# A change to a kernel

A Trainium2 kernel in raw Bass. Each change is traced through the code before it is run; then its result is given, and at the end why.

## The inputs

The reference program's inputs, by name, type and shape:

~~~text
x: float32 [6250, 256]
src: int32 [100000]
dst: int32 [100000]
L0_gnn_W1: float32 [256, 512]
L0_gnn_b1: float32 [512]
L0_gnn_W2: float32 [512, 256]
L0_gnn_b2: float32 [256]
L0_ffn_Wr: float32 [256, 8]
L0_ffn_br: float32 [8]
L0_ffn_W1: float32 [8, 256, 256]
L0_ffn_b1: float32 [8, 256]
L0_ffn_g1: float32 [8, 256]
L0_ffn_be1: float32 [8, 256]
L0_ffn_m1: float32 [8, 256]
L0_ffn_v1: float32 [8, 256]
L0_ffn_W2: float32 [8, 256, 256]
L0_ffn_b2: float32 [8, 256]
L0_ffn_g2: float32 [8, 256]
L0_ffn_be2: float32 [8, 256]
L0_ffn_m2: float32 [8, 256]
L0_ffn_v2: float32 [8, 256]
L0_ffn_Wo: float32 [8, 256, 256]
L0_ffn_bo: float32 [8, 256]
~~~

## The kernel

This version passes the check below. Parts that the changes do not touch are left out, as marked.

~~~python
import itertools
from contextlib import ExitStack
import concourse.bass as bass
from concourse import mybir
F32 = mybir.dt.float32
F16 = mybir.dt.float16
I32 = mybir.dt.int32
ALU = mybir.AluOpType
ACT = mybir.ActivationFunctionType
AX = mybir.AxisListType
ENG = mybir.EngineType
P = 128
N = 6250
D = 256
KD = D // P
HID = 512
KH = HID // P
E_EDGES = 100000
EX = 8
BINS = -(-N // P)
LAST = N - (BINS - 1) * P
NPAD = BINS * P
EP, EF = 125, 800
# ... lines 24 to 59 stand in the diff
                places[PLACES[min(n, 5)][i % 5]].append(done + i)
# ... lines 61 to 73 stand in the diff
def halves_of(x):
    return nhalf(x // EX)
def bins_of(g, half):
    return range(2 * half, min(2 * half + 2, GS[g]))
# ... lines 78 to 84 stand in the diff
                users.append(("L", x - 1, 0))
            if at == 4 and x and halves_of(x - 1) == 2:
                users.append(("L", x - 1, 1))
            users += [("E", p) for p in places[at]]
    return users
BITS = 13
MASK = (1 << BITS) - 1
KEYBASE = 0x20000000
# ... lines 93 to 97 left out
def build(nc, x, src, dst, gW1, gb1, gW2, gb2, Wr, br, bn, W1, W2, Wo, bo, out):
    xn_dram = nc.dram_tensor("xn_hilo", (NPAD, 2 * D), F16, kind="Internal").ap()
    x_dram = nc.dram_tensor("x_whole_bins", (NPAD, D), F32, kind="Internal").ap()
    with ExitStack() as ctx:
# ... lines 102 to 108 left out
        accf = acc[:].rearrange("p b d -> p (b d)")
        wsp = [sb(f"wsplit{l}", [P, EX, KD, 2, D], F16) for l in range(3)]
        wrs = sb("wrs", [P, KD, 2, EX], F16)
        gbuf = sb("gbuf", [P, SLOTS, 2 * D], F16)
        onehot = sb("onehot", [P, SLOTS, P], F16)
# ... lines 114 to 117 left out
        bofs = sb("bofs", [1, CHUNKS, RW], I32)
# ... lines 119 to 128 left out
        xt = sb("xt", [P, 2, GT, D], F32)
# ... lines 130 to 134 left out
        h2 = sb("h2", [P, 2, 2, KD, GT * P], F16)
# ... lines 136 to 177 left out
        sm = sb("sm", [BINS, 16], F32)
        smi = sb("smi", [BINS, 8], I32)
# ... lines 180 to 182 left out
        bbc = sb("bbc", [BINS, P], F32)
        dbc = sb("dbc", [BINS, P], F32)
# ... lines 185 to 189 left out
        nst = onehot[:].rearrange("p e n -> p (e n)")[:, 0:4 * 2 * D].rearrange("p (s d) -> p s d", s=4)
        dsg = hs[:].rearrange("p a d -> p (a d)")[:, 0:7 * P].rearrange("p (j q) -> p j q", q=P)
        keyf = [zz[:, i].rearrange("p h n -> p (h n)") for i in range(2)]
        keyi = [k.bitcast(I32) for k in keyf]
        edges = h1[:].rearrange("p a b k n -> p (a b k n)").bitcast(I32)[:, 0:2 * EF].rearrange("p (s n) -> p s n", s=2)
# ... lines 195 to 205 stand in the diff
        srcs = yt32[:, 1024:1024 + NENT]
        h132 = h1[:].rearrange("p a b k n -> p (a b k n)").bitcast(F32)
        Pm = [h132[:, i * NENT:i * NENT + 2 * RE] for i in range(2)]
        PmA = junk[:].bitcast(F32)[:, 0:NBLK * SLOTS]
        xt32 = xt[:].rearrange("p a t d -> p (a t d)")
# ... lines 211 to 217 left out
        PA = ps("PA", [P, 2, 512])
        PB = ps("PB", [P, 2, 512])
        PT = ps("PT", [P, 2, 512])
        PN = ps("PN", [P, 2, D])
        PL = ps("PL", [P, 2, D])
        SHARED = (PN, PL, PT[:, 1, :].rearrange("p (a d) -> p a d", a=2))
        PQ = PT[:, 0, :]
        PQk = PQ.rearrange("p (k n) -> p k n", k=KD)
        s = {n: sem(n) for n in (
            "edges_in", "x_in", "gnnw_in", "small_in", "consts", "keys", "sorted_step", "turned", "diag",
            "srcf_ready", "counted", "xT_done", "xT_sb", "x_summed", "sum_done", "nmean_ready", "x_squared", "var_ready", "xsd_ready",
            "xrs_ready", "x_stored", "proj_done", "acc_set", "xnhi_ready", "xnd_done", "wd_done", "xnlo_ready", "wlo_dve", "nst_stored0", "nst_stored1",
            "nst_stored2", "nst_stored3", "whi_ready", "wlo_ready",
            "prep_pe", "prep_dve", "prep_act", "firsts", "first_ready", "prep_own", "bn_sqrt", "sched_dve", "sched_pe", "b12_ready",
            "oh_ready", "select", "own", "nmr_ready", "max_ready", "bo_split", "ent_done", "acc_done",
# ... lines 233 to 237 left out
        gat = [sem(f"gathered{i}") for i in range(SLOTS)]
        plan = entry_plan()
        users = bank_users(plan)
        place_of = {u: i for i, u in enumerate(users)}
        third = {}
        for st in range(EX * G):
# ... lines 244 to 277 left out
        def place_by_pe(n):
            return sum(by_pe(i) for i in range(n + 1))
        def place_by_dve(n):
            return n + 1 - place_by_pe(n)
        def rest(n):
            i = place_by_pe(n) - 1
            return PA[:, i % 2, :].rearrange("p (a d) -> p a d", a=2)
        def twos(n):
            return range(2 * n, min(2 * n + 2, BINS))
        def bank(user):
            return SHARED[place_of[user] % len(SHARED)]
        turn_at = []
        block = ctx.enter_context(nc.Block())
        NW = 3 * EX + 1
        def piece(n):
# ... lines 293 to 298 left out
        def _(sp):
# ... lines 300 to 324 left out
            def load_weights(pieces):
                for n in pieces:
                    w, width, _, _ = piece(n)
# ... lines 328 to 330 left out
                    elif place(n) >= 4 and old is None:
                        sp.wait_ge(s["sched_pe"], 6 + NBLK)
# ... lines 333 to 352 left out
            def load_x(g):
                _, b = nc.values_load_multi_w_load_instructions(
                    ordi[0:1, FIRST[g]:FIRST[g + 1]], engines=[ENG.SP], min_val=0, max_val=BINS - 1,
                    skip_runtime_bounds_check_because=IN_RANGE)
                for i in range(GS[g]):
                    sp.dma_start(xt[:, g % 2, i, :], x_dram[bass.ds(b[i] * P, P), :]).then_inc(s[f"xt_in{g % 2}"], 16)
            def store(g):
                _, b = nc.values_load_multi_w_load_instructions(
                    ordi[0:1, FIRST[g]:FIRST[g + 1]], engines=[ENG.SP], min_val=0, max_val=BINS - 1,
                    skip_runtime_bounds_check_because=IN_RANGE)
                sp.wait_ge(s["y3_added"], all_thirds(EX * g + EX - 1))
                for i in range(GS[g]):
                    sp.dma_start(out[bass.ds(b[i] * P, P), :], xt[:, g % 2, i, :]).then_inc(s[f"out{g % 2}"], 16)
# ... lines 366 to 376 left out
        def _(pool):
            c = [0]
            def step(ins):
                c[0] += 1
                ins.then_inc(s["consts"], 1)
            pool.memset(acc[:, BINS - 1, :], 0.0).then_inc(s["mem0"], 1)
            step(pool.memset(ident[:], 0.0))
            step(pool.iota(pidx[:], pattern=[[0, 1]], base=0, channel_multiplier=1))
            step(pool.iota(iri[:], pattern=[[1, P]], base=0, channel_multiplier=0))
            step(pool.iota(pcoli[:], pattern=[[1, NBLK]], base=0, channel_multiplier=NBLK))
            step(pool.memset(ones[:], 1.0))
            step(pool.memset(epsln[:], EPS_LN))
# ... lines 389 to 405 stand in the diff
            step(pool.memset(negd[:], -1.0 / D))
            step(pool.tensor_scalar(cmat[:], ident[:], -1.0 / D, None, ALU.add))
            split = [0]
            def bias(ins):
                split[0] += 1
                ins.then_inc(s["bo_split"], 1)
# ... lines 412 to 424 left out
            for k in range(NENT):
                if k == TK_SLOT or k == SLOTS:
                    pool.wait_ge(s["ord_ready"], 1)
                if k >= SLOTS and k % 2 == 0:
                    pool.wait_ge(s["ent_done"], k // 2 - RING + 1)
                pool.indirect_dma_start(gbuf[:, k % SLOTS, :], None, xn_dram,
                                        bass.IndirectOffsetOnAxis(dsti[:, k:k + 1], 0)).then_inc(gat[k % SLOTS], 16)
        @block.scalar
        def _(act):
# ... lines 434 to 448 left out
            def prep(ins):
                ins.then_inc(s["prep_act"], 1)
# ... lines 451 to 472 left out
            def weight_high(n):
                _, width, hi, _ = piece(n)
                act.wait_ge(wst_in[place(n)], 16 * uses(n))
                nc.scalar.activation(hi, stage(n)[:, :, 0:width], ACT.Copy, scale=WS).then_inc(s["whi_ready"], 1)
            def weight_low(n):
                _, width, _, lo = piece(n)
# ... lines 479 to 491 left out
            nc.scalar.activation(nmean[:, 0:2 * XHALF], PL[:, 0, 0:2 * XHALF], ACT.Copy).then_inc(s["nmean_ready"], 1)
# ... lines 493 to 502 left out
            nc.scalar.activation(b12[:], PL[:, 0, :], ACT.Copy).then_inc(s["b12_ready"], 1)
# ... lines 504 to 548 left out
            def deviation(g):
                act.wait_ge(s["var_ready"], g + 1)
                nc.scalar.activation(sd[:, 0:GS[g]], mv[:, 0:GS[g], 1], ACT.Sqrt, bias=epsln[:]).then_inc(s["sd_ready"], 1)
# ... lines 552 to 584 left out
            def weights_T(g):
                act.wait_ge(s["wT_done"], g + 1)
                nc.scalar.activation(wT[:, 0:GS[g] * P], PQ[0:3 * EX, 0:GS[g] * P], ACT.Copy).then_inc(s["wT_sb"], 1)
# ... lines 588 to 635 left out
        def _(dve):
# ... lines 637 to 639 left out
            def partition_signs():
                dve.wait_ge(s["consts"], 2)
                V.tensor_scalar(gray[:, 0:1], pidx[:], 1, None, ALU.logical_shift_right).then_inc(s["diag"], 1)
# ... lines 643 to 650 left out
                V.tensor_scalar(sgn[:], gray[:, 2:10], -2.0, 1.0, ALU.mult, ALU.add).then_inc(s["diag"], 1)
                dve.wait_ge(s["diag"], 11)
                dve.wait_ge(s["consts"], 11)
                for j in range(7):
                    V.tensor_scalar(dsg[:, j, :], ident[:], sgn[:, 1 + j:2 + j], None, ALU.mult).then_inc(s["diag"], 1)
# ... lines 656 to 664 left out
            def batch_norm():
                np_ = [0]
                def own(ins, wait=True):
                    np_[0] += 1
                    ins.then_inc(s["prep_own"], 1)
# ... lines 670 to 679 left out
                for l in range(2):
                    V.tensor_tensor(prw[:, l, 3, :], prw[:, l, 3, :], prm[:, 5 * l + 2, :], ALU.add).then_inc(s["prep_dve"], 1)
# ... lines 682 to 700 left out
            def schedule():
                nS = [0]
                def st(ins, wait=True):
                    nS[0] += 1
                    ins.then_inc(s["sched_dve"], 1)
                    if wait:
# ... lines 707 to 716 stand in the diff
                st(V.tensor_tensor(sm[:, 3:4], sm[:, 2:3], sm[:, 1:2], ALU.subtract))
                st(V.scalar_tensor_tensor(out=sm[:, 5:6], in0=sm[:, 3:4], scalar=64.0, in1=bcol[0:BINS, :],
                                          op0=ALU.mult, op1=ALU.add))
                st(V.tensor_scalar(mb[:], ones[0:BINS, 0:BINS], sm[:, 5:6], None, ALU.mult))
                assert nS[0] == SCHED_B
                yield
                dve.wait_ge(s["sched_pe"], 2)
                st(V.tensor_scalar(Lm[:], PL[0:BINS, 0, 0:BINS], sm[:, 5:6], None, ALU.is_gt))
                yield
                dve.wait_ge(s["sched_pe"], 3)
                st(V.tensor_copy(sm[:, 6:8], PL[0:BINS, 1, 0:2]))
                st(V.tensor_tensor(sm[:, 8:9], sm[:, 6:7], sm[:, 3:4], ALU.add), False)
                st(V.tensor_tensor(sm[:, 9:10], sm[:, 1:2], sm[:, 6:7], ALU.subtract), False)
# ... lines 730 to 748 stand in the diff
                st(V.tensor_copy(ordi[0:1, 0:BINS], PL[0:1, 0, 0:BINS]))
                V.tensor_tensor(PmA.rearrange("p (b n) -> p b n", n=SLOTS),
                                tk[:, 0:SLOTS].unsqueeze(1).broadcast_to([P, NBLK, SLOTS]),
                                pcol[:].unsqueeze(2).broadcast_to([P, NBLK, SLOTS]),
# ... lines 753 to 764 left out
            for level in range(1, 11):
                m = 1 << level
                width = -(-EF // m) * m
                if level == 10:
                    V.tensor_scalar(keyf[1 - cur[0]], keyf[cur[0]], sgn[:, 0:1], None, ALU.mult).then_inc(s["sorted_step"], 1)
# ... lines 770 to 781 left out
            for j in range(1, 8):
# ... lines 783 to 808 left out
                V.tensor_copy(khalf[:], PB[:, 0, :]).then_inc(s["sorted_step"], 1)
                cnt_[0] += 1
                dve.wait_ge(s["sorted_step"], cnt_[0])
# ... lines 812 to 818 stand in the diff
                        halves(keyf[cur[0]], keyf[1 - cur[0]], SW, 1 << d, False)
                    cur[0] = 1 - cur[0]
# ... lines 821 to 828 left out
            turn_at.append(cnt_[0])
            assert cur[0] == SORTED_IN
# ... lines 831 to 838 stand in the diff
            dve.wait_ge(s["sched_pe"], 6)
            V.tensor_copy(pat[:, 0:SLOTS], PL[:, 1, 0:SLOTS]).then_inc(s["firsts"], 1)
            dve.wait_ge(s["firsts"], 2)
            V.tensor_scalar(dsti[:, 0:SLOTS], pati[:, 0:SLOTS], MASK, None, ALU.bitwise_and).then_inc(s["firsts"], 1)
            dve.wait_ge(s["firsts"], 3)
            V.tensor_scalar(dsti[:, 0:SLOTS], dsti[:, 0:SLOTS], N - 1, None, ALU.min).then_inc(s["first_ready"], 1)
            first_columns = slice(0, SLOTS)
            V.tensor_scalar(srcs[:, first_columns].bitcast(I32), pati[:, first_columns], BITS, MASK,
                            ALU.logical_shift_right, ALU.bitwise_and).then_inc(s["firsts"], 1)
            dve.wait_ge(s["firsts"], 4)
            V.tensor_copy(srcs[:, first_columns], srcs[:, first_columns].bitcast(I32)).then_inc(s["firsts"], 1)
            dve.wait_ge(s["firsts"], 5)
            V.scalar_tensor_tensor(out=srel[:, first_columns], in0=bk[:, first_columns], scalar=-float(P),
                                   in1=srcs[:, first_columns], op0=ALU.mult, op1=ALU.add).then_inc(s["firsts"], 1)
            for blk in range(2, NBLK):
                dve.wait_ge(s["sched_pe"], 6 + blk - 1)
                V.tensor_scalar(Pm[blk % 2], tk[:, SLOTS:], pcol[:, blk:blk + 1], None,
                                ALU.is_equal).then_inc(s["select"], 1)
                if blk == 3:
# ... lines 858 to 865 stand in the diff
            dve.wait_ge(s["select"], NBLK + 2)
            V.tensor_scalar(dsti[:, SLOTS:], pati[:, SLOTS:], MASK, None, ALU.bitwise_and).then_inc(s["select"], 1)
            dve.wait_ge(s["select"], NBLK + 3)
            V.tensor_scalar(dsti[:, SLOTS:], dsti[:, SLOTS:], N - 1, None, ALU.min).then_inc(s["ord_ready"], 1)
            def other_rows():
                V.tensor_scalar(srcs[:, SLOTS:].bitcast(I32), pati[:, SLOTS:], BITS, MASK, ALU.logical_shift_right,
                                ALU.bitwise_and).then_inc(s["select"], 1)
                dve.wait_ge(s["select"], NBLK + 4)
                V.tensor_copy(srcs[:, SLOTS:], srcs[:, SLOTS:].bitcast(I32)).then_inc(s["select"], 1)
                dve.wait_ge(s["select"], NBLK + 5)
                V.scalar_tensor_tensor(out=srel[:, SLOTS:], in0=bk[:, SLOTS:], scalar=-float(P), in1=srcs[:, SLOTS:],
                                       op0=ALU.mult, op1=ALU.add).then_inc(s["select"], 1)
                dve.wait_ge(s["select"], NBLK + 6)
            regs = [None]
            def load_bins(c):
                _, regs[0] = nc.values_load_multi_w_load_instructions(
# ... lines 882 to 899 stand in the diff
                ins.then_inc(s["own"], 1)
                count[0] = count[0] + 1
                if wait:
                    dve.wait_ge(s["own"], count[0])
            def x_and_bias(g, half):
                n, par = len(bins_of(g, half)), g % 2
                if half == 0:
                    dve.wait_ge(s[f"xt_in{par}"], loads_upto(g))
                to = xt[:, par, 2 * half:2 * half + n, :]
                V.tensor_tensor(to, to, b12[:].unsqueeze(1).broadcast_to([P, n, D]), ALU.add).then_inc(s["xb_ready"], 1)
            def rows_add(g, half):
                first, n = FIRST[g] + 2 * half, len(bins_of(g, half))
# ... lines 912 to 918 stand in the diff
                    ins = V.tensor_tensor(to, to, accf[:, bass.ds(b[i] * D, D)], ALU.add)
                ins.then_inc(s["x2_ready"], 1)
            def statistics(g, half):
                dve.wait_ge(s["x2_ready"], halves_upto(g, half))
                for i in bins_of(g, half):
                    own(V.bn_stats(stat[:, i, :], xt[:, g % 2, i, :]), i == GS[g] - 1)
# ... lines 925 to 927 left out
                for i in range(GS[g]):
                    ins = V.bn_aggr(mv[:, i, :], stat[:, i, :])
                ins.then_inc(s["var_ready"], 1)
            def shift(g):
                T = GS[g]
                dve.wait_ge(s["sd_ready"], g + 1)
                own(V.reciprocal(rstd[:, 0:T], sd[:, 0:T]))
                V.scalar_tensor_tensor(out=nmr[:, 0:T], in0=mv[:, 0:T, 0], scalar=-1.0, in1=rstd[:, 0:T],
                                       op0=ALU.mult, op1=ALU.mult).then_inc(s["nmr_ready"], 1)
            def y_low(g, half):
                w = len(bins_of(g, half)) * P
                at_ = slice(2 * half * P, 2 * half * P + w)
# ... lines 940 to 942 left out
            def maxima(g):
                T = GS[g]
# ... lines 945 to 949 left out
                V.tensor_scalar(nmx[:, 0:T], mx[:, 0:T], -1.0, None, ALU.mult).then_inc(s["max_ready"], 1)
            def router(g):
                T = GS[g]
                dve.wait_ge(s["ex_ready"], FIRST[g + 1])
# ... lines 954 to 956 left out
            def router_parts(g):
                T = GS[g]
# ... lines 959 to 966 left out
            def biases(g, half):
                n, par = len(bins_of(g, half)), g % 2
                dve.wait_ge(s["bo_done"], halves_upto(g, half))
                dve.wait_ge(s["y3_added"], third[EX * g, half])
                to = xt[:, par, 2 * half:2 * half + n, :].rearrange("p t d -> p (t d)")
                V.tensor_tensor(to, to, PQ[:, 0:n * D], ALU.add).then_inc(s["bo_added"], 1)
# ... lines 973 to 982 left out
            def weigh(x, half):
                g, e = divmod(x, EX)
                T, par = GS[g], g % 2
                if half >= halves_of(x):
                    return
                dve.wait_ge(s["l3_done"], third[x, half])
# ... lines 989 to 991 left out
                    dve.wait_ge(s["own"], own_at[g])
                else:
                    dve.wait_ge(s["y3_added"], third[x - 1, half])
                for i in range(2 * half, min(2 * half + 2, T)):
                    ins = V.scalar_tensor_tensor(out=xt[:, par, i, :], in0=bank(("L", x, half))[:, i % 2, :],
                                                 scalar=w64[:, par, i, e:e + 1],
                                                 in1=xt[:, par, i, :], op0=ALU.mult, op1=ALU.add)
                ins.then_inc(s["y3_added"], 1)
            def weight_low(n):
                _, width, hi, lo = piece(n)
                dve.wait_ge(s["whi_ready"], n + 1)
                V.scalar_tensor_tensor(out=lo, in0=stage(n)[:, :, 0:width], scalar=WS, in1=hi, op0=ALU.mult,
                                       op1=ALU.subtract).then_inc(s["wlo_dve"], 1)
# ... lines 1005 to 1012 stand in the diff
                        onehots(RING + q)
                if p < len(by_dve):
                    weight_low(by_dve[p])
                if p == PRO_AT["bias"]:
                    for half in range(nhalf(0)):
                        x_and_bias(0, half)
                if p == PRO_AT["rows"]:
                    for half in range(nhalf(0)):
                        rows_add(0, half)
                        statistics(0, half)
                if p == PRO_AT["shift"]:
                    shift(0)
# ... lines 1025 to 1031 stand in the diff
            for x in range(EX * G):
                g, e = divmod(x, EX)
# ... lines 1034 to 1040 stand in the diff
                    y_low(g + 1, 0)
                if after and e == 7:
                    maxima(g + 1)
# ... lines 1044 to 1050 stand in the diff
                    shift(g + 1)
                if after and e == BIAS_AT:
                    x_and_bias(g + 1, 0)
# ... lines 1054 to 1060 stand in the diff
                    statistics(g + 1, 0)
# ... lines 1062 to 1068 stand in the diff
                    y_low(g + 1, 1)
                if e == 0:
# ... lines 1071 to 1074 left out
                if two and e == BIAS_AT:
                    x_and_bias(g + 1, 1)
# ... lines 1077 to 1083 stand in the diff
            for half in range(2):
                weigh(EX * G - 1, half)
        @block.tensor
        def _(pe):
            T_ = nc.tensor
            pa, pb = [x_[:].rearrange("p a n -> p (a n)") for x_ in (PA, PB)]
# ... lines 1090 to 1107 left out
            def prep():
# ... lines 1109 to 1123 left out
                T_.matmul(PL[:, 1, 0:EX], ones[0:1, :], br1[:], start=True, stop=True).then_inc(s["prep_pe"], 1)
# ... lines 1125 to 1169 left out
            def weights_rest(pieces):
                for n in pieces:
                    _, width, hi, _ = piece(n)
# ... lines 1173 to 1176 left out
                    T_.matmul(rest(n)[:, :, 0:width], nid[:], hi, start=False, stop=True).then_inc(s["wd_done"], 1)
# ... lines 1178 to 1189 left out
            for j in range(1, 8):
# ... lines 1191 to 1202 left out
                if j == 5:
                    pe.wait_ge(s["sched_dve"], SCHED_B)
                    T_.matmul(PL[0:BINS, 0, 0:BINS], mb[:], ident[0:BINS, 0:BINS], start=True,
                              stop=True).then_inc(s["sched_pe"], 1)
                rows_rest(XN_AT.get((j, "A"), ()))
# ... lines 1208 to 1224 stand in the diff
                    pe.wait_ge(s["sorted_step"], at(next(turn)))
                    for b in range(4 * hf, 4 * hf + 4):
                        last = T_.transpose(pb[:, b * P:(b + 1) * P], keyf[cur][:, b * P:(b + 1) * P], ident[:])
# ... lines 1228 to 1237 left out
                if j == 4:
# ... lines 1239 to 1241 left out
                    T_.matmul(PL[0:BINS, 0, 1:2], cnt[:, 1:BINS + 1], ones[:, 0:1], start=True,
                              stop=True).then_inc(s["sched_pe"], 1)
                if j == 5:
                    pe.wait_ge(s["sched_dve"], SCHED_B + 1)
                    T_.matmul(PL[0:BINS, 1, 0:2], Lm[:], sm[:, 3:5], start=True, stop=True).then_inc(s["sched_pe"], 1)
                rows_rest(XN_AT.get((j, "B"), ()))
            in_pairs = [n for n in range(NW) if by_pe(n)]
# ... lines 1249 to 1255 stand in the diff
                                 PmA[:, blk * SLOTS:(blk + 1) * SLOTS], start=i == 0, stop=i == NBLK - 1)
            last.then_inc(s["sched_pe"], 1)
            for blk in range(NBLK):
                pe.wait_ge(s["select"], blk + 1)
                for i in range(2):
                    last = T_.matmul(PT[:, i, 0:RE], keyf[SORTED_IN][:, blk * P:(blk + 1) * P],
                                     Pm[blk % 2][:, i * RE:(i + 1) * RE], start=blk == 0, stop=blk == NBLK - 1)
                last.then_inc(s["sched_pe"], 1)
            def evicted(user):
                at_ = place_of[user]
                if at_ < len(SHARED):
# ... lines 1267 to 1287 stand in the diff
                if g and not half:
                    pe.wait_ge(s["bo_added"], halves_upto(g, -1))
# ... lines 1290 to 1292 left out
                for i in bins_of(g, half):
# ... lines 1294 to 1332 left out
            def L2(x, h):
# ... lines 1334 to 1341 left out
                for k in range(KD):
                    for wp, yp in PASSES:
                        last = T_.matmul(PB[:, h, 0:w], wsp[1][:, e, k, wp, h * P:(h + 1) * P],
                                         h1[:, e % 2, yp, k, 0:w], start=n == 0, stop=n == 5)
                        n += 1
                last.then_inc(s["l2_done"], 1)
            def L3(x, half):
                g, e = divmod(x, EX)
                if half >= halves_of(x):
                    return
                pe.wait_ge(s["z2_ready"], 2 * x + 2)
                pe.wait_ge(s["lo2_ready"], 2 * x + 2)
                evicted(("L", x, half))
                to = bank(("L", x, half))
                for i in range(2 * half, min(2 * half + 2, GS[g])):
                    n = 0
                    for k in range(KD):
                        for wp, yp in PASSES:
                            last = T_.matmul(to[:, i % 2, :], h2[:, e % 2, yp, k, i * P:(i + 1) * P],
# ... lines 1361 to 1372 stand in the diff
            L1(0, 0)
            L1(0, 1)
            for x in range(EX * G):
                g, e = divmod(x, EX)
                after = g + 1 < G
# ... lines 1378 to 1412 left out
            for half in range(2):
# ... lines 1414 to 1420 stand in the diff
W_SORT = 4
# ... lines 1422 to 1424 left out
SCHED_B = 11
SCHED_M = SCHED_B + 9
SCHED_T = SCHED_M + 5
# ... lines 1428 to 1432 left out
def shares(table):
    at, first = {}, 0
# ... lines 1435 to 1437 left out
    return at, first
XN_AT, xn_all = shares([(3, "A", 1), (3, "B", 4), (4, "A", 1), (4, "B", 4), (5, "A", 2), (5, "B", 3),
                        (6, "A", 1), (6, "S", 2), (6, "B", 4), (7, "A", 3)])
assert xn_all == TWOS
WARM_GAP = 10
# ... lines 1443 to 1450 stand in the diff
    from concourse import mybir as _mybir
    from concourse.bass_utils import run_bass_kernel_spmd as _run
# ... lines 1453 to 1465 left out
~~~

## The check

Each version is built for the chip and then run in the instruction-level simulator with its race detector on. The run must end, and the outputs must be finite and agree with the reference within bounds. A version can fail by a data race, a semaphore race, a deadlock, NaN or inf, wrong values, a read of memory that it has not written, or a refusal by the build. The simulator fills memory that was never written with NaN and refuses most reads of bytes that still belong to an earlier tile.

## Change 1, to the kernel above

~~~diff
--- before.py
+++ after.py
@@ -24,36 +24,36 @@
 EDGE_ROWS = [(0, 112), (112, 13)]
 SW = 1024
 NBLK = SW // P
-TILES = -(-E_EDGES // P)
-BOUND = TILES + BINS - 1
+UNIT = 2 * P
+UNITS = -(-E_EDGES // UNIT)
+BOUND = UNITS + BINS - 1
 GT = 4
 GS = [1, 2, 3, 3] + [GT] * 7 + [3] * 4
 G = len(GS)
 FIRST = [sum(GS[:g]) for g in range(G + 1)]
-NENT = BOUND
-NPAIR = NENT // 2
-HE = NENT // 2
 EPC = 10
-CHUNKS = NENT // EPC
+CHUNKS = -(-BOUND // EPC)
+NU = EPC * CHUNKS
+NENT = 2 * NU
 RW = 12
-assert FIRST[G] == BINS and NENT % 2 == 0 and NENT == EPC * CHUNKS
+assert FIRST[G] == BINS and NU <= 512
 SLOTS = 18
 RING = SLOTS // 2
 TK_SLOT = (SLOTS * D - NENT) // D
 RE = (NENT - SLOTS) // 2
 def need(bins):
     return BOUND * bins // BINS
-def pairs_upto(bins):
-    return -(-need(bins) // 2)
-def pairs_for(g):
-    return pairs_upto(FIRST[g + 1])
+def units_upto(bins):
+    return NU if bins == BINS else need(bins)
+def units_for(g):
+    return units_upto(FIRST[g + 1])
 def entry_plan():
-    done = PRO_PAIRS
+    done = PRO_UNITS
     plan = []
     for g in range(G):
         for e in range(EX):
-            goal, left = (pairs_for(g + 1), DUE - e) if e < DUE and g + 1 < G else \
-                (pairs_for(g + 2), EX + DUE - e) if e >= DUE and g + 2 < G else (done, 1)
+            goal, left = (units_for(g + 1), DUE - e) if e < DUE and g + 1 < G else \
+                (units_for(g + 2), EX + DUE - e) if e >= DUE and g + 2 < G else (done, 1)
             n = -(-max(goal - done, 0) // left)
             places = [[] for _ in range(5)]
             for i in range(n):
@@ -61,13 +61,13 @@
             done += n
             plan.append([sorted(p) for p in places])
     flat = [p for step in plan for place in step for p in place]
-    order = iter(range(PRO_PAIRS, done))
+    order = iter(range(PRO_UNITS, done))
     plan = [[[next(order) for _ in place] for place in step] for step in plan]
     for g in range(1, G):
         if nhalf(g) == 2:
             x = EX * (g - 1) + DUE - 1
-            assert sum(len(p) for step in plan[:x] for p in step) + PRO_PAIRS >= pairs_upto(FIRST[g] + 2)
-    assert nhalf(0) == 1 and done == NPAIR and len(flat) == NPAIR - PRO_PAIRS
+            assert sum(len(p) for step in plan[:x] for p in step) + PRO_UNITS >= units_upto(FIRST[g] + 2)
+    assert nhalf(0) == 1 and done == NU and len(flat) == NU - PRO_UNITS
     return plan
 def nhalf(g):
     return 2 if GS[g] > 2 else 1
@@ -78,7 +78,7 @@
 def halves_upto(g, half):
     return sum(nhalf(i) for i in range(g)) + half + 1
 def bank_users(plan):
-    users = [("E", p) for p in range(PRO_PAIRS)]
+    users = [("E", p) for p in range(PRO_UNITS)]
     for x, places in enumerate(plan + [[[]] * 5]):
         for at in range(5):
             if at == 2 and x:
@@ -195,11 +195,12 @@
         cbi = nst[:, 0, 0:2 * (BINS + 1)].bitcast(I32)
         cbf = nst[:, 1, 0:2 * (BINS + 1)].bitcast(F32)
         gb32 = gbuf[:].rearrange("p s d -> p (s d)").bitcast(F32)
-        iotk = gb32[:, 0:NENT]
+        iotu = gb32[:, 0:NU]
+        tu = gb32[:, NU:2 * NU]
+        Mm = gb32[:, 2 * NU:3 * NU]
         tk = gb32[:, SLOTS * D - NENT:SLOTS * D]
-        Mm = gb32[:, 2 * NENT:3 * NENT]
         bk = hT[:].rearrange("p k n -> p (k n)")[:, 0:NENT]
-        prw = gb32[0:2 * EX, 4 * NENT:4 * NENT + 8 * P].rearrange("p (l q n) -> p l q n", l=2, q=4)
+        prw = gb32[0:2 * EX, SLOTS * D - 8 * P:SLOTS * D].rearrange("p (l q n) -> p l q n", l=2, q=4)
         yt32 = yT[:].rearrange("p q a k n -> p (q a k n)").bitcast(F32)
         pat = yt32[:, 0:NENT]
         srcf = yt32[:, 0:EF]
@@ -389,17 +390,17 @@
             step(pool.memset(epsbn[:], EPS_BN))
             step(pool.memset(cnt[:], 0.0))
             step(pool.iota(cbi, pattern=[[P, BINS + 1]], base=0, channel_multiplier=0))
-            step(pool.iota(iotk.bitcast(I32), pattern=[[1, NENT]], base=0, channel_multiplier=0))
+            step(pool.iota(iotu.bitcast(I32), pattern=[[1, NU]], base=0, channel_multiplier=0))
             pool.wait_ge(s["consts"], 10)
             step(pool.affine_select(out=ident[:], in_=ident[:], compare_op=ALU.not_equal, fill=1.0, base=0,
                                     pattern=[[-1, P]], channel_multiplier=1))
             step(pool.tensor_copy(iota_row[:], iri[:]))
             step(pool.tensor_copy(pcol[:], pcoli[:]))
             step(pool.tensor_copy(bcol[:], pidx[:]))
-            step(pool.tensor_copy(tk, iotk.bitcast(I32)))
+            step(pool.tensor_copy(tu, iotu.bitcast(I32)))
             step(pool.tensor_copy(cbf, cbi))
             pool.wait_ge(s["consts"], 16)
-            step(pool.tensor_copy(iotk, tk))
+            step(pool.tensor_copy(iotu, tu))
             step(pool.tensor_scalar(nid[:], ident[:], -1.0, None, ALU.mult))
             step(pool.tensor_scalar(wid[:], ident[:], WS, None, ALU.mult))
             step(pool.tensor_scalar(cntb[:], cbf, -1.0, 0.5, ALU.mult, ALU.add))
@@ -707,10 +708,10 @@
                         dve.wait_ge(s["sched_dve"], nS[0])
                 dve.wait_ge(s["sched_pe"], 1)
                 st(V.tensor_scalar(smi[:, 0:2], PL[0:BINS, 0, 0:2], -0.5, E_EDGES / 2.0, ALU.mult, ALU.add))
-                st(V.tensor_scalar(smi[:, 2:3], smi[:, 0:1], 7, None, ALU.logical_shift_right), False)
-                st(V.tensor_scalar(sm[:, 0:1], smi[:, 1:2], 127.0, None, ALU.add))
+                st(V.tensor_scalar(smi[:, 2:3], smi[:, 0:1], UNIT_LOG, None, ALU.logical_shift_right), False)
+                st(V.tensor_scalar(sm[:, 0:1], smi[:, 1:2], UNIT - 1.0, None, ALU.add))
                 st(V.tensor_copy(smi[:, 3:4], sm[:, 0:1]))
-                st(V.tensor_scalar(smi[:, 4:5], smi[:, 3:4], 7, None, ALU.logical_shift_right))
+                st(V.tensor_scalar(smi[:, 4:5], smi[:, 3:4], UNIT_LOG, None, ALU.logical_shift_right))
                 st(V.tensor_copy(sm[:, 1:2], smi[:, 2:3]), False)
                 st(V.tensor_copy(sm[:, 2:3], smi[:, 4:5]), False)
                 st(V.memset(sm[:, 4:5], 1.0))
@@ -730,19 +731,20 @@
                 st(V.tensor_scalar(Rm[:], iota_row[0:BINS, 0:BINS], sm[:, 7:8], None, ALU.is_equal), False)
                 st(V.tensor_scalar(bbc[:], ones[0:BINS, :], bcol[0:BINS, :], None, ALU.mult))
                 st(V.tensor_scalar(dbc[:], ones[0:BINS, :], sm[:, 9:10], None, ALU.mult), False)
-                st(V.tensor_scalar(Mm[0:BINS, :], iotk[0:BINS, :], sm[:, 6:7], None, ALU.is_ge))
-                st(V.scalar_tensor_tensor(out=Mm[0:BINS, :], in0=iotk[0:BINS, :], scalar=sm[:, 8:9],
+                st(V.tensor_scalar(Mm[0:BINS, :], iotu[0:BINS, :], sm[:, 6:7], None, ALU.is_ge))
+                st(V.scalar_tensor_tensor(out=Mm[0:BINS, :], in0=iotu[0:BINS, :], scalar=sm[:, 8:9],
                                           in1=Mm[0:BINS, :], op0=ALU.is_lt, op1=ALU.mult))
                 assert nS[0] == SCHED_M
                 yield
                 dve.wait_ge(s["sched_pe"], 4)
+                st(V.tensor_tensor(tu, iotu, PA[:, 0, 0:NU], ALU.add), False)
+                st(V.tensor_copy(bk.rearrange("p (u i) -> p u i", i=2),
+                                 PB[:, 0, 0:NU].unsqueeze(2).broadcast_to([P, NU, 2])))
                 for i in range(2):
-                    st(V.tensor_copy(bk[:, i * HE:(i + 1) * HE], PB[:, i, 0:HE]), False)
-                    st(V.tensor_tensor(tk[:, i * HE:(i + 1) * HE], iotk[:, i * HE:(i + 1) * HE],
-                                       PA[:, i, 0:HE], ALU.add), False)
-                dve.wait_ge(s["sched_dve"], nS[0])
-                st(V.tensor_scalar(bofs[0:1, :, 0:EPC], bk[0:1, :].rearrange("p (c m) -> p c m", m=EPC), float(D),
-                                   None, ALU.mult))
+                    st(V.tensor_scalar(tk.rearrange("p (u i) -> p u i", i=2)[:, :, i], tu, 2.0, float(i), ALU.mult,
+                                       ALU.add), False)
+                st(V.tensor_scalar(bofs[0:1, :, 0:EPC], bk[0:1, :].rearrange("p (c m i) -> p c m i", m=EPC, i=2)[:, :, :, 0],
+                                   float(D), None, ALU.mult))
                 assert nS[0] == SCHED_T
                 yield
                 dve.wait_ge(s["sched_pe"], 5)
@@ -812,7 +814,7 @@
                 dve.wait_ge(s["turned"], 4 * (j - 1) + 4)
                 compare(khalf[:], PB[:, 1, :], o[:, 0:512], o[:, 512:SW])
                 cur[0] = 1 - cur[0]
-                for d in range(9, 0 if j < 7 else TILE_LOG, -1):
+                for d in range(9, 0 if j < 7 else UNIT_LOG, -1):
                     if d == 1:
                         last_step(keyf[cur[0]], keyf[1 - cur[0]], 2)
                     else:
@@ -831,8 +833,8 @@
             for blk in range(2):
                 V.tensor_scalar(Pm[blk % 2], tk[:, SLOTS:], pcol[:, blk:blk + 1], None,
                                 ALU.is_equal).then_inc(s["select"], 1)
-            def onehots(p):
-                for k in (2 * p, 2 * p + 1):
+            def onehots(u):
+                for k in (2 * u, 2 * u + 1):
                     ins = V.tensor_scalar(onehot[:, k % SLOTS, :], iota_row[:], srel[:, k:k + 1], None, ALU.is_equal)
                 ins.then_inc(s["oh_ready"], 1)
             pati = pat.bitcast(I32)
@@ -858,8 +860,8 @@
                     dve.wait_ge(s["firsts"], 6)
                     dve.wait_ge(s["bo_split"], 7)
                 if blk >= 3:
-                    for p in range(2 * blk - 6, min(2 * blk - 4, RING)):
-                        onehots(p)
+                    for u in range(2 * blk - 6, min(2 * blk - 4, RING)):
+                        onehots(u)
             dve.wait_ge(s["sched_pe"], 6 + NBLK)
             for i in range(2):
                 V.tensor_copy(pat[:, SLOTS + i * RE:SLOTS + (i + 1) * RE], PT[:, i, 0:RE]).then_inc(s["select"], 1)
@@ -882,18 +884,16 @@
                     bofs[0:1, c:c + 1, 0:EPC].rearrange("p c m -> p (c m)"), engines=[ENG.DVE],
                     min_val=0, max_val=(BINS - 1) * D,
                     skip_runtime_bounds_check_because=IN_RANGE)
-            def add_pair(p, mask=True):
-                if 2 * p % EPC == 0:
-                    load_bins(2 * p // EPC)
-                dve.wait_ge(s["ent_done"], p + 1)
-                for i in range(2):
-                    k = 2 * p + i
-                    if i and mask and p + RING < NPAIR:
-                        onehots(p + RING)
-                    if k:
-                        dve.wait_ge(s["acc_done"], k)
-                    to = accf[:, bass.ds(regs[0][k % EPC], D)]
-                    V.tensor_tensor(to, to, bank(("E", p))[:, i, :], ALU.add).then_inc(s["acc_done"], 1)
+            def add_unit(u, mask=True):
+                if u % EPC == 0:
+                    load_bins(u // EPC)
+                dve.wait_ge(s["ent_done"], u + 1)
+                if u:
+                    dve.wait_ge(s["acc_done"], u)
+                to = accf[:, bass.ds(regs[0][u % EPC], D)]
+                V.tensor_tensor(to, to, bank(("E", u))[:, 0, :], ALU.add).then_inc(s["acc_done"], 1)
+                if mask and u + RING < NU:
+                    onehots(u + RING)
             count = [0]
             own_at = {}
             def own(ins, wait=True):
@@ -912,7 +912,7 @@
                 _, b = nc.values_load_multi_w_load_instructions(
                     ordi[0:1, first:first + n], engines=[ENG.DVE], min_val=0, max_val=BINS - 1,
                     skip_runtime_bounds_check_because=IN_RANGE)
-                dve.wait_ge(s["acc_done"], min(2 * pairs_upto(first + n), NENT))
+                dve.wait_ge(s["acc_done"], units_upto(first + n))
                 dve.wait_ge(s["xb_ready"], halves_upto(g, half))
                 for i in range(n):
                     to = xt[:, g % 2, 2 * half + i, :]
@@ -1005,8 +1005,8 @@
             by_dve = [n for n in range(W_FIRST) if not by_pe(n)]
             dve.wait_ge(s["b12_ready"], 1)
             dve.wait_ge(s["xnhi_ready"], TWOS)
-            for p in range(PRO_PAIRS):
-                add_pair(p, p >= 4)
+            for p in range(PRO_UNITS):
+                add_unit(p, p >= 4)
                 if p == 3:
                     other_rows()
                     for q in range(4):
@@ -1025,7 +1025,7 @@
                 if p == PRO_AT["y_low"]:
                     for half in range(nhalf(0)):
                         y_low(0, half)
-            assert len(by_dve) <= PRO_PAIRS
+            assert len(by_dve) <= PRO_UNITS
             maxima(0)
             for h in range(2):
                 lo1(0, h)
@@ -1034,7 +1034,7 @@
                 after = g + 1 < G
                 two = after and nhalf(g + 1) == 2
                 for p in plan[x][0]:
-                    add_pair(p)
+                    add_unit(p)
                 if x + 1 < EX * G:
                     lo1(x + 1, 0)
                 if after and e == 6:
@@ -1044,7 +1044,7 @@
                 if e == 2:
                     biases(g, 0)
                 for p in plan[x][1]:
-                    add_pair(p)
+                    add_unit(p)
                 if x + 1 < EX * G:
                     lo1(x + 1, 1)
                 if after and e == 5:
@@ -1054,7 +1054,7 @@
                 if x:
                     weigh(x - 1, 0)
                 for p in plan[x][2]:
-                    add_pair(p)
+                    add_unit(p)
                 lo2(x, 0)
                 if two and e == DUE - 1:
                     rows_add(g + 1, 0)
@@ -1062,7 +1062,7 @@
                 if e == 2 and halves_of(x) == 2:
                     biases(g, 1)
                 for p in plan[x][3]:
-                    add_pair(p)
+                    add_unit(p)
                 for n in W_LATE.get(x - 1, ()):
                     weight_low(n)
                 if two and e == 6:
@@ -1077,7 +1077,7 @@
                 if x:
                     weigh(x - 1, 1)
                 for p in plan[x][4]:
-                    add_pair(p)
+                    add_unit(p)
                 if after and e == DUE - 1:
                     rows_add(g + 1, nhalf(g + 1) - 1)
                     statistics(g + 1, nhalf(g + 1) - 1)
@@ -1208,17 +1208,15 @@
                 if j == 6:
                     pe.wait_ge(s["sched_dve"], SCHED_M)
                     pe.wait_ge(s["sorted_step"], upto[0] + 6)
-                    for i in range(2):
-                        T_.matmul(PB[:, i, 0:HE], bbc[:], Mm[0:BINS, i * HE:(i + 1) * HE], start=True, stop=True)
-                        last = T_.matmul(PA[:, i, 0:HE], dbc[:], Mm[0:BINS, i * HE:(i + 1) * HE], start=True, stop=True)
-                    last.then_inc(s["sched_pe"], 1)
+                    T_.matmul(PB[:, 0, 0:NU], bbc[:], Mm[0:BINS, :], start=True, stop=True)
+                    T_.matmul(PA[:, 0, 0:NU], dbc[:], Mm[0:BINS, :], start=True, stop=True).then_inc(s["sched_pe"], 1)
                 if j == 7:
                     pe.wait_ge(s["sched_dve"], SCHED_T)
                     T_.matmul(PL[:, 0, 0:BINS], bbc[:], Rm[:], start=True, stop=True).then_inc(s["sched_pe"], 1)
                 rows_rest(XN_AT.get((j, "S"), ()))
                 cur = (cur + j) % 2
                 if j == 6:
-                    pe.wait_ge(s["sched_dve"], SCHED_T - 1)
+                    pe.wait_ge(s["sched_dve"], SCHED_M + 2)
                 if j == 1 or (j, "A") not in XN_AT and j > 2:
                     warm(pb)
                 for hf in range(2):
@@ -1249,7 +1247,7 @@
             weights_rest(in_pairs[:W_SORT])
             pe.wait_ge(s["firsts"], 1)
             n = next(turn)
-            for i, blk in enumerate([*range(0, NBLK, 2), *range(1, NBLK, 2)]):
+            for i, blk in enumerate([0, 1, 4, 5, 2, 3, 6, 7]):
                 if i % (NBLK // 2) == 0:
                     pe.wait_ge(s["sorted_step"], n - 1 if i == 0 else n)
                 last = T_.matmul(PL[:, 1, 0:SLOTS], keyf[SORTED_IN][:, blk * P:(blk + 1) * P],
@@ -1267,21 +1265,20 @@
                     return
                 last = users[at_ - len(SHARED)]
                 if last[0] == "E":
-                    pe.wait_ge(s["acc_done"], 2 * last[1] + 2)
+                    pe.wait_ge(s["acc_done"], last[1] + 1)
                 else:
                     pe.wait_ge(s["y3_added"], third[last[1], last[2]])
-            def entries(p):
-                to = bank(("E", p))
-                if p == 2:
+            def entries(u):
+                to = bank(("E", u))[:, 0, :]
+                if u == 2:
                     pe.wait_ge(s["select"], NBLK + 2)
-                pe.wait_ge(s["oh_ready"], p + 1)
-                evicted(("E", p))
-                for i in range(2):
-                    k = 2 * p + i
+                pe.wait_ge(s["oh_ready"], u + 1)
+                evicted(("E", u))
+                for k in (2 * u, 2 * u + 1):
                     m = k % SLOTS
                     pe.wait_ge(gat[m], 16 * (k // SLOTS + 1))
-                    T_.matmul(to[:, i, :], onehot[:, m, :], gbuf[:, m, 0:D], start=True, stop=False)
-                    last = T_.matmul(to[:, i, :], onehot[:, m, :], gbuf[:, m, D:2 * D], start=False, stop=True)
+                    T_.matmul(to, onehot[:, m, :], gbuf[:, m, 0:D], start=k == 2 * u, stop=False)
+                    last = T_.matmul(to, onehot[:, m, :], gbuf[:, m, D:2 * D], start=False, stop=k == 2 * u + 1)
                 last.then_inc(s["ent_done"], 1)
             def y_T(g, half):
                 pe.wait_ge(s["y_ready"], FIRST[g] + bins_of(g, half)[-1] + 1)
@@ -1361,12 +1358,12 @@
                                              wsp[2][:, e, k, wp, :], start=n == 0, stop=n == 5)
                             n += 1
                 last.then_inc(s["l3_done"], 1)
-            for p in range(PRO_PAIRS):
+            for p in range(PRO_UNITS):
                 entries(p)
                 weights_rest(in_pairs[p + W_SORT:p + W_SORT + 1])
                 if p == PRO_AT["y_T"]:
                     y_T(0, 0)
-            assert len(in_pairs) <= PRO_PAIRS + W_SORT
+            assert len(in_pairs) <= PRO_UNITS + W_SORT
             pe.wait_ge(s["wlo_ready"], place_by_pe(W_FIRST - 1))
             pe.wait_ge(s["wlo_dve"], place_by_dve(W_FIRST - 1))
             logits(0)
@@ -1414,7 +1411,7 @@
                 L3(EX * G - 1, half)
 IN_RANGE = ("a bin is a sum of at most BINS - 1 ones of the schedule's masks, or the place of the one in a row "
             "of a permutation matrix, whatever the edges are")
-PRO_PAIRS = 13
+PRO_UNITS = 13
 DUE = 5
 BIAS_AT = 3
 XRS_AT = {2: 8, 4: 2}
@@ -1443,8 +1440,8 @@
 WARM_N = 10
 PASSES = [(0, 0), (0, 1), (1, 0)]
 LOCAL_CUR = 56 % 2
-TILE_LOG = 7
-SORTED_IN = (56 + 28 + 70 - TILE_LOG) % 2
+UNIT_LOG = 8
+SORTED_IN = (56 + 28 + 70 - UNIT_LOG) % 2
 def kernel(**inputs):
     import numpy as _np
     import concourse.bacc as _bacc
~~~

### Trace

1. Hunks in order.
- Constants: `UNIT = 256`, `UNITS`, `BOUND`, `CHUNKS`, `NU`, `NENT = 2 * NU`; `TK_SLOT` and `RE` follow. Pairs become units in the plan and in `bank_users`.
- Views of `gb32`: `iotu`, `tu`, `Mm` packed from 0; `prw` moved to the tail of `gbuf`, where `tk` lies.
- Pool: the iota and two copies act on `iotu`/`tu`; nothing on Pool writes `tk` now.
- `schedule()`: shifts by `UNIT_LOG`; `Mm` is NU wide; `tu`, `bk`, `tk`, `bofs` rebuilt from `PA[:, 0]`, `PB[:, 0]`; one `sched_dve` wait removed.
- Sort: the last level stops one step earlier; `SORTED_IN` changes.
- `add_unit`: one add and one `acc_done` per unit; `onehots` after the add.
- `rows_add`, `evicted`: new `acc_done` values.
- PE: two schedule matmuls instead of four; wait `SCHED_M + 2`; new block order; `entries` sums four matmuls in half 0 of a shared bank.

2. Numbers. BINS = 49. UNITS = ceil(100000/256) = 391, BOUND = 439, CHUNKS = 44, NU = 440, NENT = 880 (was 782 + 48 = 830, CHUNKS 83). RE = 431, TK_SLOT = (4608 − 880)//256 = 14. Matmul outputs of 440 and 431 fp32 columns fit a 512-column bank. `srcs = yt32[:, 1024:1904]`, `pat` 0:880 and `Pm` at 0:862 and 880:1742 do not overlap each other. The sizes of `yT`, `h1`, `hT`, `dsti`, `srel` are in lines left out. The last units: `need(46)` = 412, and `units_upto(49)` = 440 makes `done == NU` hold.

3. Layout of `gb32` (4608 words, 256 per slot): `iotu` 0:440, `tu` 440:880, `Mm` 880:1320, `tk` 3728:4608, `prw` 3584:4608. Formerly `prw` was 3320:4344 and `tk` 3778:4608, with Pool's `tensor_copy(tk, iotk...)` as its first writer. Does the new first writer meet a live `prw`? It is now the DVE `tensor_scalar` into `tk`, after `dve.wait_ge(s["sched_pe"], 4)`, a value PE raises at sort level j = 6. The printed `prw` access is in DVE's `batch_norm`; the accesses on PE and ACT are in lines left out. The Pool write has left that region and its replacement comes late in the sort. The printed lines show no clash.

4. Pool copies. `consts` counts: `cbi` iota 9, `iotu` iota 10, then `wait_ge(consts, 10)`, so `tensor_copy(tu, iotu.bitcast(I32))` (15) reads a finished iota. `tensor_copy(iotu, tu)` follows `wait_ge(consts, 16)`. Both are fenced.

5. `sched_dve` counts, SCHED_M = 20, SCHED_T = 25. New block: `tu` add = 21 (no wait), `bk` copy = 22 (waits for 22), `tk` writes = 23 and 24 (no wait), `bofs` = 25 (waits for 25). Five increments, so the assert holds. The removed `wait_ge(sched_dve, nS[0])` guarded `bk` before `bofs`; the wait for 22 now covers both `tu` before the `tk` writes and `bk` before `bofs`. The wait for 25 covers `tk` before `PmA` and `Pm` read it. `tu` overwritten at 21 was last read by Pool's copy that produced `iotu`, which DVE had already consumed for `Mm`. Each DVE instruction has one PSUM input; the stride-0 broadcast is on a read. PE's `wait_ge(sched_dve, SCHED_M + 2)` = 22 covers the reads of `PA[:, 0]` (21) and `PB[:, 0]` (22), the only PSUM reads of the block, before the transposes into `pb`.

6. The single `then_inc(sched_pe)` sits on the second matmul. The Trainium skill (TensorE: Matmul & The Clock Gate) states that matmuls start and end in program order, so value 4 covers both banks.

7. Schedule values. For bin b, first unit = start >> 8, end = (end + 255) >> 8; the spans sum to at most 391 + 48 = 439. `tu` = u + (first − offset) is the sorted unit; `tk` = 2·tu + i is the tile, at most 781. Unit 439 is padding: its `Mm` column is all zero, so `bk` = 0, `tu` = 439, tiles 878 and 879, inside the 1024 values of `pcol` (8·partition + blk). Those tiles lie past edge 100000; `dsti` is clamped to N − 1. The padding key value is in lines left out. A masked source field at or above N gives `srel` ≥ 128 with bin 0, matching no `iota_row` column; real unit 390 holds the same padding under another bin. `bofs[c, m]` takes `bk[20c + 2m]`, the bin of unit 10c + m, read as `regs[0][u % EPC]` after `load_bins(u // EPC)`; c runs to 43.

8. Sort depth. At j = 7 the loop was d = 9, 8 and is now d = 9 only. With the 512/512 compare before it, the row splits into four runs of 256, which is one unit. The old two steps gave eight runs of 128. Parity: old (154 − 7) % 2 = 1, new (154 − 8) % 2 = 0; one flip of `cur` is gone, so `assert cur[0] == SORTED_IN` holds. Tiles 2tu and 2tu + 1 are blocks of one partition covering one run, so any order inside it gives the same sum.

9. Block order. Which blocks does step n − 1 write? The last step, d = 9, compares at distance 256 within each 512 half: the low result covers columns 0:256 and 512:768, blocks 0, 1, 4, 5; the high result covers 2, 3, 6, 7. The old order fits the same rule: distance 128 puts the low result in even blocks. The body of `halves` is left out; under that split the waits n − 1 at i = 0 and n at i = 4 match.

10. Unit ring. `entries(u)`: start only at k = 2u, four matmuls in one group, one bank. `evicted` waits `acc_done` ≥ last + 1, the single add reading that bank. `add_unit(0)` waits `ent_done` 1; u = 200 waits `ent_done` 201 and `acc_done` 200; u = 439 waits 440 and 439. `onehots(u + 9)` writes slots (2u + 18) % 18, last read by `entries(u)`, covered by `ent_done` ≥ u + 1; it stops at u = 430, giving 440 `oh_ready` increments. The add formerly had `onehots` between its two halves; now the next DVE reader of `acc` waits on `acc_done`. Pool's gather k = 18 waits `ent_done` 1, k = 878 waits 431, and `gat` for k = 879 needs 16·49.

11. Gathers over the schedule views. Slots 0 to 13 (words 0:3584) overwrite `iotu`, `tu`, `Mm`, all last read before `first_ready`. Slot 14 (3584:3840) meets `tk` at 3728, and `k == TK_SLOT` waits `ord_ready`, raised after every `tk` read through `select`.

12. `rows_add` waits `acc_done` ≥ `units_upto`. For the first group, `need(1)` = 8 ≤ 13 prologue units. Floor division is the old bound in new units: bins rank by ascending span, so the first n spans sum to an integer at most 439·n/49. `PRO_AT["rows"]` is left out; the old wait needed 8 pairs (`need(1)` = 16), the same trip. No new deadlock there.

13. Weighing. No printed line gives a race, a wrong count or an illegal operand. The riskiest new access is the DVE write of `tk` over `prw`, held back by `dve.wait_ge(s["sched_pe"], 4)`, followed by the reordered blocks under the n − 1 wait and the unseen sizes for NENT = 880. The version should pass.

Verdict before the run: it passes the check (chance of passing: 80 in 100).

### Result

The version passed the check. It also gave the right result on a Trainium2 chip.

## Why change 1 passed

A near version failed with a data race:

~~~text
PsumBankConflict: PSUM bank conflict (core 0): DVE READ(PN) and the earlier PE WRITE(PN) both use PSUM bank 6, partitions 0-31, and nothing orders them: the earlier instruction is PE instruction #507 and engine DVE is only synchronized with PE instructions through #489.
Prior Instruction I-16456 :  PE Matmult out=[dt.float32@PN_set+256:[[512, 128], [1, 256]]] in=[dt.float16@gbuf_set+3840:[[9216, 128], [1, 256]], dt.float16@onehot_set+896:[[2304, 128], [1, 128]]] start_tensor_calc=False stop_tensor_calc=True tile_size=(128, 128) tile_position=(0, 0)  update:S[ent_done]++1
[cut]
~~~

From that version to this one (the hunks that bear on the fault; 4 others are left out):

~~~diff
--- before.py
+++ after.py
@@ -222,5 +222,5 @@
         PN = ps("PN", [P, 2, D])
         PL = ps("PL", [P, 2, D])
-        SHARED = [b[:, i, :] for i in range(2) for b in (PN, PL, PT[:, 1, :].rearrange("p (a d) -> p a d", a=2))]
+        SHARED = (PN, PL, PT[:, 1, :].rearrange("p (a d) -> p a d", a=2))
         PQ = PT[:, 0, :]
         PQk = PQ.rearrange("p (k n) -> p k n", k=KD)
@@ -892,5 +892,5 @@
                     dve.wait_ge(s["acc_done"], u)
                 to = accf[:, bass.ds(regs[0][u % EPC], D)]
-                V.tensor_tensor(to, to, slot(("E", u)), ALU.add).then_inc(s["acc_done"], 1)
+                V.tensor_tensor(to, to, bank(("E", u))[:, 0, :], ALU.add).then_inc(s["acc_done"], 1)
                 if mask and u + RING < NU:
                     onehots(u + RING)
@@ -1260,14 +1260,15 @@
                                      Pm[blk % 2][:, i * RE:(i + 1) * RE], start=blk == 0, stop=blk == NBLK - 1)
                 last.then_inc(s["sched_pe"], 1)
-            def evicted(*now):
-                ahead_ = [users[place_of[u] - len(SHARED)] for u in now if place_of[u] >= len(SHARED)]
-                added = [u for _, u, *_ in [a for a in ahead_ if a[0] == "E"]]
-                weighed = [third[a[1], a[2] // 2] for a in ahead_ if a[0] == "L"]
-                if added:
-                    pe.wait_ge(s["acc_done"], max(added) + 1)
-                if weighed:
-                    pe.wait_ge(s["y3_added"], max(weighed))
+            def evicted(user):
+                at_ = place_of[user]
+                if at_ < len(SHARED):
+                    return
+                last = users[at_ - len(SHARED)]
+                if last[0] == "E":
+                    pe.wait_ge(s["acc_done"], last[1] + 1)
+                else:
+                    pe.wait_ge(s["y3_added"], third[last[1], last[2]])
             def entries(u):
-                to = slot(("E", u))
+                to = bank(("E", u))[:, 0, :]
                 if u == 2:
                     pe.wait_ge(s["select"], NBLK + 2)
~~~

The ring of shared PSUM banks is where the change could most easily have broken. A unit now fills only half a bank, `bank(("E", u))[:, 0, :]`, yet each user still takes a whole 2 KiB bank from the three in `SHARED = (PN, PL, PT[:, 1, :]...)`. `evicted` makes PE wait for the user three places back, the last reader of that bank. For an `"L"` user the wait is on `y3_added`; for a unit it is `pe.wait_ge(s["acc_done"], last[1] + 1)`. DVE reads only after `dve.wait_ge(s["ent_done"], u + 1)`. So PE's write and DVE's read never overlap in one bank.

The near version cut `SHARED` into six half-bank slots, so `evicted` looked six users back. Units 0 and 3 then took the two halves of `PN`, and `entries(3)` waited on no add. The message shows such a pair: a PE matmul into `PN_set+256` from onehot slot 896/128 = 7 and the second half of `gbuf` slot 7 (3840 = 7·512 + 256), raising `ent_done`. That is likely k = 7, the last matmul of unit 3, against likely the add of unit 0 reading `PN[:, 0, :]`.

The rule is in the Trainium skill (PSUM — Partial Sum Buffer): two engines on one bank and quadrant collide even at disjoint columns, with an error and wrong data. The message applies the same rule. The near version on a chip: not run.

The trace in hindsight. The forecast was right. Step 10 decided it: `evicted` waits for the single add that reads the bank, though the step never asked about the unused half, the point on which the near version broke. One sentence of step 5 is false as written: not each DVE instruction of the block has a PSUM input. Only 21 and 22 have one, and the `tk` writes and `bofs` have none. The limit of one PSUM input per instruction still holds. Steps 2, 3, 7, 9, 11 and 12 rested on left-out lines: buffer sizes for NENT = 880, the accesses to `prw` on PE and ACT, the padding key, the body of `halves`, Pool's wait before the first gathers, `PRO_AT["rows"]`. Step 9's split into blocks 0, 1, 4, 5 was inferred. The pass settles these doubts for the check; the chip run gave right values. Step 13 ranked `tk` over `prw` riskiest, not the bank ring.

To carry over. When a change shrinks a matmul output to part of a PSUM bank in a ring of reused buffers, check that PE's wait covers the last reader of the whole bank, not only of the same columns.
